# Graph attention: spatial and channel softmax mixing, ELU, gated blend

A Trainium2 kernel in raw Bass, and a series of changes to it. Each change is traced through the code, then its result is given.

The kernel splits each of 16 images into four quarters and runs 64 steps as a software pipeline: in slot `t` the engines work on steps `t`, `t - 1`, `t - 2` and `t - 3` and prepare image `b + 1`. The sync queue loads quarters of `x`, builds the channel-shifted copies `near` and stores results; the tensor queue makes projections, scores, transposes, the Gram band and the attention sums in `z`. The scalar queue moves PSUM results and computes exponentials, the vector queue does maxima, normalisation, channel mixing and the ELU, and the gpsimd queue blends with `x`. Hand-overs between queues, and several within one queue, are ordered by counting semaphores, by a direct wait or through a chain of waits. PSUM has eight banks in use: `xp`, `score`, `et`, `gb` and four `z` banks, two per step parity.

## The reference

~~~python
import numpy as np
import jax
import jax.numpy as jnp
def _softmax(x, axis=-1):
    return jax.nn.softmax(x, axis=axis)
def _gelu(x):
    return jax.nn.gelu(x, approximate=True)
def _silu(x):
    return jax.nn.silu(x)
def _sigmoid(x):
    return jax.nn.sigmoid(x)
def _layernorm(x, axis=-1, eps=1e-5):
    m = jnp.mean(x, axis=axis, keepdims=True)
    v = jnp.var(x, axis=axis, keepdims=True)
    return (x - m) / jnp.sqrt(v + eps)
def _scatter_add(tgt, idx, src, axis=0):
    return tgt.at[idx].add(src)
def _segment_sum(src, seg, n):
    return jax.ops.segment_sum(src, seg, n)
kernel_name = 'mk_conv_seq_d1_conv_nchw256_f40d03'
def setup_inputs(seed: int = 0):
    np.random.seed(seed)
    _w = jnp.asarray
    def _rec_inputs():
        import jax
        import jax.numpy as jnp
        _gk = jax.random.key(seed)
        x = 7.22e-05 + 1 * jax.random.normal(jax.random.fold_in(_gk, 1), (16, 256, 64, 32), jnp.float32)
        return x
    x = _rec_inputs()
    def _L0_conv_setup():
        import jax, jax.numpy as jnp
        import numpy as np
        B, C, H, W = (16, 256, 64, 32)
        HID = C // 8
        NEG = -9000000000000000.0
        def _spatial_adj(h, w):
            ii, jj = np.meshgrid(np.arange(h), np.arange(w), indexing='ij')
            pi, pj = (ii.reshape(-1), jj.reshape(-1))
            di = np.abs(pi[:, None] - pi[None, :])
            dj = np.abs(pj[:, None] - pj[None, :])
            return (di <= 1) & (dj <= 1) & ~((di == 0) & (dj == 0))
        def _channel_adj(c):
            i = np.arange(c)
            return np.abs(i[:, None] - i[None, :]) == 1
        def _bn_relu(y, g, b, m, v):
            inv = g / jnp.sqrt(v + 1e-05)
            return jax.nn.relu(y * inv[:, None, None] + (b - m * inv)[:, None, None])
        key = jax.random.key(seed)
        ks = jax.random.split(key, 12)
        return {'x': jax.random.normal(ks[0], (B, C, H, W), dtype=jnp.float32), 'wa': jax.random.normal(ks[1], (HID, C), dtype=jnp.float32) * 0.05, 'ga': jax.random.uniform(ks[2], (HID,), dtype=jnp.float32) + 0.5, 'ba': jax.random.normal(ks[3], (HID,), dtype=jnp.float32) * 0.1, 'ma': jnp.zeros((HID,), dtype=jnp.float32), 'va': jnp.ones((HID,), dtype=jnp.float32), 'ws': jax.random.normal(ks[4], (HID, C), dtype=jnp.float32) * 0.05, 'gs': jax.random.uniform(ks[5], (HID,), dtype=jnp.float32) + 0.5, 'bs': jax.random.normal(ks[6], (HID,), dtype=jnp.float32) * 0.1, 'ms': jnp.zeros((HID,), dtype=jnp.float32), 'vs': jnp.ones((HID,), dtype=jnp.float32), 'gama': jax.random.uniform(ks[7], (1,), dtype=jnp.float32)}
    _L0_conv_all = _L0_conv_setup()
    _L0_conv_in = {k: v for k, v in _L0_conv_all.items() if k in ('wa', 'ga', 'ba', 'ma', 'va', 'ws', 'gs', 'bs', 'ms', 'vs', 'gama', )}
    del _L0_conv_all
    return {
        "x": x,
        "L0_conv_wa": _L0_conv_in["wa"],
        "L0_conv_ga": _L0_conv_in["ga"],
        "L0_conv_ba": _L0_conv_in["ba"],
        "L0_conv_ma": _L0_conv_in["ma"],
        "L0_conv_va": _L0_conv_in["va"],
        "L0_conv_ws": _L0_conv_in["ws"],
        "L0_conv_gs": _L0_conv_in["gs"],
        "L0_conv_bs": _L0_conv_in["bs"],
        "L0_conv_ms": _L0_conv_in["ms"],
        "L0_conv_vs": _L0_conv_in["vs"],
        "L0_conv_gama": _L0_conv_in["gama"],
    }
def reference(x, L0_conv_wa, L0_conv_ga, L0_conv_ba, L0_conv_ma, L0_conv_va, L0_conv_ws, L0_conv_gs, L0_conv_bs, L0_conv_ms, L0_conv_vs, L0_conv_gama):
    import jax
    import jax.numpy as jnp
    def _L0_conv_ref(x, wa, ga, ba, ma, va, ws, gs, bs, ms, vs, gama):
        import jax, jax.numpy as jnp
        import numpy as np
        B, C, H, W = (16, 256, 64, 32)
        HID = C // 8
        NEG = -9000000000000000.0
        def _spatial_adj(h, w):
            ii, jj = np.meshgrid(np.arange(h), np.arange(w), indexing='ij')
            pi, pj = (ii.reshape(-1), jj.reshape(-1))
            di = np.abs(pi[:, None] - pi[None, :])
            dj = np.abs(pj[:, None] - pj[None, :])
            return (di <= 1) & (dj <= 1) & ~((di == 0) & (dj == 0))
        def _channel_adj(c):
            i = np.arange(c)
            return np.abs(i[:, None] - i[None, :]) == 1
        def _bn_relu(y, g, b, m, v):
            inv = g / jnp.sqrt(v + 1e-05)
            return jax.nn.relu(y * inv[:, None, None] + (b - m * inv)[:, None, None])
        b, c, h, w = x.shape
        n = h * w
        adj = jnp.asarray(_spatial_adj(h, w))
        cadj = jnp.asarray(_channel_adj(c))
        alpha = _bn_relu(jnp.einsum('bchw,oc->bohw', x, wa), ga, ba, ma, va)
        sigma = _bn_relu(jnp.einsum('bchw,oc->bohw', x, ws), gs, bs, ms, vs)
        xf = x.reshape(b, c, n)
        af = alpha.reshape(b, -1, n)
        sf = sigma.reshape(b, -1, n)
        att = jnp.einsum('bkn,bkm->bnm', af, sf)
        att = jax.nn.softmax(jnp.where(adj, att, NEG), axis=2)
        h_s = jnp.einsum('bnm,bcm->bcn', att, xf).reshape(b, c, h, w)
        Gc = jnp.einsum('bcn,bdn->bcd', xf, xf)
        catt = jax.nn.softmax(jnp.where(cadj, Gc, NEG), axis=2)
        h_p = jnp.einsum('bcd,bdn->bcn', catt, xf).reshape(b, c, h, w)
        h_prime = jax.nn.elu(h_s + h_p)
        return (1.0 - gama) * x + gama * h_prime
    def _gn(v, G=32, eps=1e-5):
        B_, C_, H_, W_ = v.shape
        g = v.reshape(B_, G, C_ // G, H_, W_)
        m = jnp.mean(g, axis=(2, 3, 4), keepdims=True)
        s = jnp.var(g, axis=(2, 3, 4), keepdims=True)
        return ((g - m) / jnp.sqrt(s + eps)).reshape(v.shape)
    def _ln_c(v, eps=1e-6):
        m = jnp.mean(v, axis=1, keepdims=True)
        s = jnp.var(v, axis=1, keepdims=True)
        return (v - m) / jnp.sqrt(s + eps)
    def _ln_t(v, eps=1e-5):
        m = jnp.mean(v, axis=-1, keepdims=True)
        s = jnp.var(v, axis=-1, keepdims=True)
        return (v - m) / jnp.sqrt(s + eps)
    def _to_tokens(v):
        B_, C_, H_, W_ = v.shape
        return v.reshape(B_, C_, H_ * W_).transpose(0, 2, 1)
    def _from_tokens(t, like):
        B_, C_, H_, W_ = like.shape
        return t.transpose(0, 2, 1).reshape(B_, C_, H_, W_)
    x = _L0_conv_ref(x, L0_conv_wa, L0_conv_ga, L0_conv_ba, L0_conv_ma, L0_conv_va, L0_conv_ws, L0_conv_gs, L0_conv_bs, L0_conv_ms, L0_conv_vs, L0_conv_gama)
    return x
_drawn_inputs = setup_inputs
def setup_inputs(seed=0):
    import zlib
    import numpy as np
    out = dict(_drawn_inputs(seed))
    spreads = {'L0_conv_ma': (0.0, 0.1),
     'L0_conv_va': (1.0, 0.6),
     'L0_conv_ms': (0.0, 0.3),
     'L0_conv_vs': (1.0, 0.594)}
    factors = {}
    for name, (base, spread) in spreads.items():
        noise = np.random.default_rng([zlib.crc32(name.encode()), seed]).standard_normal(out[name].shape)
        drawn = base * np.exp(spread * noise) if base else spread * noise
        out[name] = jnp.asarray(drawn.astype(out[name].dtype))
    for name, factor in factors.items():
        out[name] = (out[name] * factor).astype(out[name].dtype)
    return out
~~~

## The kernel

This version passes the check below.

~~~python
from contextlib import ExitStack
import concourse.bass as bass
from concourse import mybir
B, C, H, W = 16, 256, 64, 32
HID = C // 8
P = 128
HALF = C // P
N = H * W
QUARTERS = P // HID
QR = H // QUARTERS
QN = QR * W
WIN = 4 * W
KEYS = WIN // 2
GROUPS = N // WIN
GQ = GROUPS // QUARTERS
STEPS = B * QUARTERS
XBUFS = 3
BLENDS = 4
NEG = -9000000000000000.0
BAND = HID + 1
SHIFT = 64
EDGE, HALO = 128, 384
SPREAD = 112
NEARS = 4 * 16
C_ID, C_DOWN = 0, P
C_BAND = 2 * P
C_END = C_BAND + 3 * BAND
C_MASK = C_END + 4
MASKS = 6 * WIN
C_ALL = C_MASK + MASKS
V_GAMA, V_ONE, V_MINUS = 8, 9, 10
def graph_attention(nc, x, w_t, vectors, constants, out):
    fp32, bf16 = mybir.dt.float32, mybir.dt.bfloat16
    ALU = mybir.AluOpType
    ACT = mybir.ActivationFunctionType
    AX = mybir.AxisListType
    x_img = x.rearrange("b (p h) r w -> b p h (r w)", h=HALF)
    out_img = out.rearrange("b (p h) r w -> b p h (r w)", h=HALF)
    ctx = ExitStack()
    with ctx:
        def sb(name, shape, dt=fp32):
            return ctx.enter_context(nc.sbuf_tensor(name, shape, dt))
        def bank(name):
            return ctx.enter_context(nc.psum_tensor(name, [P, 512], fp32))
        def sem(name):
            return ctx.enter_context(nc.semaphore(name))
        xs = [sb(f"x{j}", [P, HALF, N + 2 * W]) for j in range(XBUFS)]
        near = [sb(f"near{j}", [P, HALF, N]) for j in range(2)]
        upper = [sb(f"upper{j}", [P, GROUPS + 1, C]) for j in range(2)]
        const = sb("const", [P, C_ALL])
        ident_b = sb("ident_b", [P, P], bf16)
        mask_b = sb("mask_b", [P, MASKS], bf16)
        wt = sb("wt", [P, HALF, 2 * HID])
        vec = sb("vec", [P, 11])
        bn = sb("bn", [P, 8, 2])
        mix = sb("mix", [P, 2])
        query = [sb(f"query{j}", [P, QN]) for j in range(2)]
        key = [sb(f"key{j}", [P, QN + 2 * W]) for j in range(2)]
        neg_max = [sb(f"neg_max{i}", [P, GQ]) for i in range(2)]
        row_sum = [sb(f"row_sum{i}", [P, GQ]) for i in range(2)]
        row_inv = [sb(f"row_inv{i}", [P, GQ]) for i in range(2)]
        probs = [sb(f"probs{i}", [P, GQ, WIN]) for i in range(2)]
        probs_t = [sb(f"probs_t{i}", [P, GQ * P]) for i in range(2)]
        band = sb("band", [P, 3, BAND])
        gram = sb("gram", [P, 3])
        gram_e = sb("gram_e", [P, 2, 2])
        pair_max = sb("pair_max", [P, 2])
        gram_d = sb("gram_d", [P, 2, 2])
        gram_x = sb("gram_x", [P, 2, 2])
        pair_sum = sb("pair_sum", [P, 2])
        pair_inv = sb("pair_inv", [P, 2])
        catt = sb("catt", [P, 2, 2])
        elu = [sb(f"elu{i}", [P, HALF, QN]) for i in range(2)]
        blend = [sb(f"blend{i}", [P, HALF, QN]) for i in range(BLENDS)]
        xp = bank("xp")
        score = bank("score")
        et = bank("et")
        gb = bank("gb")
        z = [[bank(f"z{i}{h}") for h in range(HALF)] for i in range(2)]
        const_in = sem("const_in")
        ident_in = sem("ident_in")
        x_in = [[sem(f"x_in{j}{q}") for q in range(QUARTERS)] for j in range(XBUFS)]
        near_in = [[sem(f"near_in{j}{q}") for q in range(QUARTERS)] for j in range(2)]
        stored = [sem(f"stored{i}") for i in range(BLENDS)]
        pads_done = sem("pads_done")
        near_zero = sem("near_zero")
        casts_done = sem("casts_done")
        bn_step = sem("bn_step")
        bn_var = sem("bn_var")
        bn_root = sem("bn_root")
        bn_done = sem("bn_done")
        z_open = sem("z_open")
        xt_done = sem("xt_done")
        xt_out = sem("xt_out")
        query_done = sem("query_done")
        query_out = sem("query_out")
        key_done = sem("key_done")
        key_out = sem("key_out")
        halo_done = sem("halo_done")
        halo_out = sem("halo_out")
        score_done = sem("score_done")
        max_done = sem("max_done")
        exp_done = sem("exp_done")
        inv_done = sem("inv_done")
        norm_done = sem("norm_done")
        pt_done = sem("pt_done")
        pt_out = sem("pt_out")
        gram_done = sem("gram_done")
        gram_step = sem("gram_step")
        gram_side = sem("gram_side")
        shift_done = sem("shift_done")
        gram_ready = sem("gram_ready")
        gram_exp = sem("gram_exp")
        catt_done = sem("catt_done")
        product_done = sem("product_done")
        mix_done = sem("mix_done")
        z_half = sem("z_half")
        z_done = sem("z_done")
        ez_done = sem("ez_done")
        elu_done = sem("elu_done")
        gama_done = sem("gama_done")
        keep_done = sem("keep_done")
        blend_done = sem("blend_done")
        block = ctx.enter_context(nc.Block())
        ident = const[:, C_ID:C_ID + P]
        slots = range(-QUARTERS, STEPS + 3)
        def real(s):
            return 0 <= s < STEPS
        def cols(q):
            return slice(W + q * QN, W + (q + 1) * QN)
        @block.sync
        def _(sp):
            def load_x(b, q):
                if b >= XBUFS:
                    s = (b - XBUFS) * QUARTERS + q
                    sp.wait_ge(halo_done, b - XBUFS + 1)
                    sp.wait_ge(product_done, 2 * s + 2)
                    sp.wait_ge(keep_done, s + 1)
                    sp.wait_ge(near_in[(b - XBUFS) % 2][q], NEARS * ((b - XBUFS) // 2 + 1))
                sp.dma_start(xs[b % XBUFS][:, :, cols(q)], x_img[b][:, :, q * QN:(q + 1) * QN])\
                    .then_inc(x_in[b % XBUFS][q], 16)
            def build_near(b, q):
                sp.wait_ge(x_in[b % XBUFS][q], 16 * (b // XBUFS + 1))
                if b >= 2:
                    sp.wait_ge(mix_done, 2 * ((b - 2) * QUARTERS + q) + 2)
                j, signal = b % 2, near_in[b % 2][q]
                xb = xs[b % XBUFS]
                for lo, hi in ((0, SPREAD), (SPREAD, P - 1)):
                    sp.dma_start(near[j][lo + 1:hi + 1, 0, q * QN:(q + 1) * QN], xb[lo:hi, 1, cols(q)]).then_inc(signal, 16)
                    sp.dma_start(near[j][lo:hi, 1, q * QN:(q + 1) * QN], xb[lo + 1:hi + 1, 0, cols(q)]).then_inc(signal, 16)
            def store(s):
                sp.wait_ge(blend_done, s + 1)
                q = s % QUARTERS
                sp.dma_start(out_img[s // QUARTERS, :, :, q * QN:(q + 1) * QN], blend[s % BLENDS][:, :, :])\
                    .then_inc(stored[s % BLENDS], 16)
            sp.dma_start(const[:, 0:C_BAND], constants[:, 0:C_BAND]).then_inc(ident_in, 16)
            load_x(0, 0)
            sp.dma_start(vec[:, :], vectors).then_inc(const_in, 16)
            sp.dma_start(wt[:, :, :], w_t).then_inc(const_in, 16)
            for q in range(1, QUARTERS):
                load_x(0, q)
            sp.dma_start(const[:, C_BAND:], constants[:, C_BAND:]).then_inc(const_in, 16)
            sp.wait_ge(near_zero, 2)
            for t in slots:
                b, q = t // QUARTERS, t % QUARTERS
                if b + 2 < B:
                    load_x(b + 2, q)
                if b + 1 < B:
                    build_near(b + 1, q)
                if real(t - 3):
                    store(t - 3)
            for i in range(BLENDS):
                sp.wait_ge(stored[i], 16 * (STEPS // BLENDS))
        @block.gpsimd
        def _(pool):
            def keep_x(s):
                b, q = s // QUARTERS, s % QUARTERS
                if s == 0:
                    pool.wait_ge(bn_var, 1)
                pool.wait_ge(x_in[b % XBUFS][q], 16 * (b // XBUFS + 1))
                if s >= BLENDS:
                    pool.wait_ge(stored[s % BLENDS], 16 * (s // BLENDS))
                nc.gpsimd.tensor_scalar(blend[s % BLENDS][:, :, :], xs[b % XBUFS][:, :, cols(q)], mix[:, 0:1], mix[:, 1:2],
                                        ALU.mult, ALU.add).then_inc(keep_done, 1)
            def add_elu(s):
                pool.wait_ge(keep_done, s + 1)
                pool.wait_ge(gama_done, s + 1)
                nc.gpsimd.tensor_tensor(blend[s % BLENDS][:, :, :], elu[s % 2][:, :, :], blend[s % BLENDS][:, :, :],
                                        ALU.add).then_inc(blend_done, 1)
            for j in range(XBUFS):
                nc.gpsimd.memset(xs[j][:, :, 0:W], 0.0).then_inc(pads_done, 1)
                nc.gpsimd.memset(xs[j][:, :, W + N:], 0.0).then_inc(pads_done, 1)
            for j in range(2):
                nc.gpsimd.memset(near[j][:, :, :], 0.0).then_inc(near_zero, 1)
            for t in slots:
                if real(t - 1):
                    keep_x(t - 1)
                if real(t - 3):
                    add_elu(t - 3)
        @block.scalar
        def _(act):
            def move_xt(b, q, i):
                g = GQ * q + 2 * i
                act.wait_ge(xt_done, 2 * QUARTERS * b + 2 * q + i + 1)
                if b >= 2:
                    act.wait_ge(z_done, (b - 2) * QUARTERS + q + 1)
                nc.scalar.activation(upper[b % 2][:, g:g + 2, :], xp[:, :].rearrange("p (v c) -> p v c", v=2),
                                     ACT.Copy).then_inc(xt_out, 1)
            def move_query(b):
                act.wait_ge(query_done, b + 1)
                nc.scalar.activation(query[b % 2][:, :], gb[:, :], ACT.Relu, bias=bn[:, 7, 0:1], scale=bn[:, 6, 0:1])\
                    .then_inc(query_out, 1)
            def move_key(b):
                act.wait_ge(key_done, b + 1)
                nc.scalar.activation(key[b % 2][:, W:W + QN], gb[:, :], ACT.Relu, bias=bn[:, 7, 1:2],
                                     scale=bn[:, 6, 1:2]).then_inc(key_out, 1)
            def move_halo(b):
                act.wait_ge(halo_done, b + 1)
                nc.scalar.activation(key[b % 2][:, :].rearrange("p (r w) -> p r w", w=W)[:, 0:QR + 2:QR + 1, :],
                                     gb[:, HALO:HALO + 2 * W].rearrange("p (r w) -> p r w", w=W), ACT.Relu,
                                     bias=bn[:, 7, 1:2], scale=bn[:, 6, 1:2]).then_inc(halo_out, 1)
                if b >= 2:
                    act.wait_ge(z_done, (b - 1) * QUARTERS)
                nc.scalar.activation(upper[b % 2][0:KEYS, GROUPS, :], gb[0:KEYS, EDGE:EDGE + C], ACT.Copy)\
                    .then_inc(halo_out, 1)
            def exp_scores(s):
                act.wait_ge(max_done, s + 1)
                if s >= 2:
                    act.wait_ge(pt_done, s - 1)
                for v in range(GQ):
                    last = nc.scalar.activation(probs[s % 2][:, v, :], score[:, v * WIN:(v + 1) * WIN], ACT.Exp,
                                                bias=neg_max[s % 2][:, v:v + 1], accum_out=row_sum[s % 2][:, v:v + 1])
                last.then_inc(exp_done, 1)
            def exp_gram(b):
                act.wait_ge(gram_ready, b + 1)
                nc.scalar.activation(gram_x[:, :, :], gram_d[:, :, :], ACT.Exp).then_inc(gram_exp, 1)
            def weigh_own(s, h):
                b, q = s // QUARTERS, s % QUARTERS
                act.wait_ge(catt_done, b + 1)
                if s < 2:
                    act.wait_ge(z_open, 1)
                if s >= 2:
                    act.wait_ge(elu_done, 2 * (s - 2) + h + 1)
                nc.scalar.activation(z[s % 2][h][:, :], xs[b % XBUFS][:, 1 - h, cols(q)], ACT.Identity,
                                     scale=catt[:, h, 1 - h:2 - h], bias=vec[:, V_ONE:V_ONE + 1]).then_inc(product_done, 1)
            def exp_z(s, h):
                act.wait_ge(z_done, s + 1)
                if s >= 2:
                    act.wait_ge(blend_done, s - 1)
                nc.scalar.activation(elu[s % 2][:, h, :], z[s % 2][h][:, :], ACT.Exp, bias=vec[:, V_MINUS:V_MINUS + 1])\
                    .then_inc(ez_done, 1)
            def times_gama(s):
                act.wait_ge(elu_done, 2 * s + 2)
                nc.scalar.activation(elu[s % 2][:, :, :], elu[s % 2][:, :, :], ACT.Identity,
                                     scale=vec[:, V_GAMA:V_GAMA + 1]).then_inc(gama_done, 1)
            act.wait_ge(bn_var, 1)
            nc.scalar.activation(bn[:, 1, :], bn[:, 0, :], ACT.Sqrt).then_inc(bn_root, 1)
            act.wait_ge(bn_done, 1)
            for t in slots:
                b, q = t // QUARTERS, t % QUARTERS
                if b + 1 < B:
                    move_xt(b + 1, q, 0)
                for h in range(HALF):
                    if real(t - 3):
                        exp_z(t - 3, h)
                if real(t):
                    exp_scores(t)
                if b + 1 < B:
                    move_xt(b + 1, q, 1)
                if q == 1 and 0 <= b < B:
                    exp_gram(b)
                if q == 2 and b + 1 < B:
                    move_query(b + 1)
                if q == 3 and b + 1 < B:
                    move_key(b + 1)
                for h in range(HALF):
                    if real(t - 1):
                        weigh_own(t - 1, h)
                if real(t - 3):
                    times_gama(t - 3)
                if q == 3 and b + 1 < B:
                    move_halo(b + 1)
        @block.vector
        def _(dve):
            steps = [0]
            def chain(ins):
                steps[0] += 1
                ins.then_inc(bn_step, 1)
                dve.wait_ge(bn_step, steps[0])
            gram_steps = [0]
            def then(ins):
                gram_steps[0] += 1
                ins.then_inc(gram_step, 1)
                dve.wait_ge(gram_step, gram_steps[0])
            def maxima(s):
                dve.wait_ge(score_done, s + 1)
                nc.vector.reduce_max(neg_max[s % 2][:, :], score[:, :].rearrange("p (v m) -> p v m", m=WIN), AX.X,
                                     negate=True).then_inc(max_done, 1)
            def normalise(s):
                dve.wait_ge(exp_done, s + 1)
                nc.vector.reciprocal(row_inv[s % 2][:, :], row_sum[s % 2][:, :]).then_inc(inv_done, 1)
                dve.wait_ge(inv_done, s + 1)
                nc.vector.tensor_tensor(probs[s % 2][:, :, :], probs[s % 2][:, :, :],
                                        row_inv[s % 2][:, :].unsqueeze(2).to_broadcast([P, GQ, WIN]),
                                        ALU.mult).then_inc(norm_done, 1)
            def move_probs(s):
                dve.wait_ge(pt_done, s + 1)
                if s >= 2:
                    dve.wait_ge(z_done, s - 1)
                nc.vector.tensor_copy(probs_t[s % 2][:, :], et[:, :]).then_inc(pt_out, 1)
            def mix_channels(s, h):
                b, q = s // QUARTERS, s % QUARTERS
                dve.wait_ge(near_in[b % 2][q], NEARS * (b // 2 + 1))
                dve.wait_ge(product_done, 2 * s + h + 1)
                zh = z[s % 2][h]
                nc.vector.scalar_tensor_tensor(zh[:, :], near[b % 2][:, h, q * QN:(q + 1) * QN], catt[:, h, h:h + 1],
                                               zh[:, :], ALU.mult, ALU.add).then_inc(mix_done, 1)
            def elu_out(s, h):
                dve.wait_ge(ez_done, 2 * s + h + 1)
                nc.vector.scalar_tensor_tensor(elu[s % 2][:, h, :], elu[s % 2][:, h, :], 1.0, z[s % 2][h][:, :],
                                               ALU.min, ALU.max).then_inc(elu_done, 1)
            def gram_pick(b):
                dve.wait_ge(gram_done, b + 1)
                then(nc.vector.tensor_tensor(band[:, :, :], const[:, C_BAND:C_BAND + 3 * BAND]
                                             .rearrange("p (l k) -> p l k", l=3),
                                             gb[:, 0:BAND].unsqueeze(1).to_broadcast([P, 3, BAND]),
                                             ALU.mult))
                nc.vector.reduce_sum(gram[:, :], band[:, :, :], AX.X).then_inc(gram_side, 1)
            def gram_softmax_in(b):
                dve.wait_ge(gram_side, b + 1)
                flat = gram_e[:, :, :].rearrange("p s l -> p (s l)")
                nc.vector.tensor_tensor(flat[:, 0:3], gram[:, :], const[:, C_END:C_END + 3], ALU.add)
                dve.wait_ge(shift_done, b + 1)
                then(nc.vector.tensor_tensor(flat[:, 3:4], gb[:, SHIFT:SHIFT + 1], const[:, C_END + 3:C_END + 4],
                                             ALU.add))
                then(nc.vector.reduce_max(pair_max[:, :], gram_e[:, :, :], AX.X))
                nc.vector.tensor_tensor(gram_d[:, :, :], gram_e[:, :, :],
                                        pair_max[:, :].unsqueeze(2).to_broadcast([P, 2, 2]),
                                        ALU.subtract).then_inc(gram_ready, 1)
            def gram_softmax_out(b):
                dve.wait_ge(gram_exp, b + 1)
                then(nc.vector.reduce_sum(pair_sum[:, :], gram_x[:, :, :], AX.X))
                then(nc.vector.reciprocal(pair_inv[:, :], pair_sum[:, :]))
                nc.vector.tensor_tensor(catt[:, :, :], gram_x[:, :, :],
                                        pair_inv[:, :].unsqueeze(2).to_broadcast([P, 2, 2]),
                                        ALU.mult).then_inc(catt_done, 1)
            dve.wait_ge(ident_in, 16)
            nc.vector.tensor_copy(ident_b[:, :], ident).then_inc(casts_done, 1)
            dve.wait_ge(const_in, 48)
            nc.vector.tensor_copy(mask_b[:, :], const[:, C_MASK:C_MASK + MASKS]).then_inc(casts_done, 1)
            part = vec[:, 0:8].rearrange("p (s n) -> p n s", s=2)
            chain(nc.vector.tensor_scalar(bn[:, 0, :], part[:, 3, :], 1e-5, None, ALU.add))
            nc.vector.tensor_scalar(mix[:, 0:1], vec[:, 8:9], -1.0, 1.0, ALU.mult, ALU.add)
            nc.vector.tensor_scalar(mix[:, 1:2], vec[:, 8:9], -1.0, None, ALU.mult).then_inc(bn_var, 1)
            dve.wait_ge(bn_root, 1)
            chain(nc.vector.reciprocal(bn[:, 2, :], bn[:, 1, :]))
            chain(nc.vector.tensor_tensor(bn[:, 3, :], bn[:, 0, :], bn[:, 2, :], ALU.mult))
            chain(nc.vector.tensor_tensor(bn[:, 4, :], bn[:, 1, :], bn[:, 3, :], ALU.add))
            chain(nc.vector.tensor_scalar(bn[:, 3, :], bn[:, 4, :], 0.5, None, ALU.mult))
            chain(nc.vector.reciprocal(bn[:, 5, :], bn[:, 3, :]))
            chain(nc.vector.tensor_tensor(bn[:, 6, :], part[:, 0, :], bn[:, 5, :], ALU.mult))
            chain(nc.vector.tensor_tensor(bn[:, 2, :], part[:, 2, :], bn[:, 6, :], ALU.mult))
            nc.vector.tensor_tensor(bn[:, 7, :], part[:, 1, :], bn[:, 2, :], ALU.subtract).then_inc(bn_done, 1)
            for t in slots:
                b, q = t // QUARTERS, t % QUARTERS
                if q == 1 and 0 <= b < B:
                    gram_softmax_in(b)
                if real(t):
                    maxima(t)
                for h in range(HALF):
                    if real(t - 3):
                        elu_out(t - 3, h)
                if q == 1 and 0 <= b < B:
                    gram_softmax_out(b)
                if real(t):
                    normalise(t)
                if q == 0 and 0 <= b < B:
                    gram_pick(b)
                if real(t - 1):
                    move_probs(t - 1)
                for h in range(HALF):
                    if real(t - 1):
                        mix_channels(t - 1, h)
        @block.tensor
        def _(pe):
            def mm(o, l, r, start, stop, **kw):
                return nc.tensor.matmul(o, l, r, start=start, stop=stop, skip_group_check=True, **kw)
            def transpose_x(b, q, i):
                xb = xs[b % XBUFS]
                pe.wait_ge(x_in[b % XBUFS][q], 16 * (b // XBUFS + 1))
                if b + q + i > 0:
                    pe.wait_ge(xt_out, 2 * QUARTERS * b + 2 * q + i)
                for v in range(2):
                    at0 = (GQ * q + 2 * i + v) * WIN
                    for h in range(HALF):
                        last = nc.tensor.transpose(xp[:, v * C + h * P:v * C + (h + 1) * P], xb[:, h, at0:at0 + WIN], ident)
                last.then_inc(xt_done, 1)
            def project(b, weights, signal):
                xb = xs[b % XBUFS]
                for h in range(HALF):
                    for q in range(QUARTERS):
                        last = mm(gb[q * HID:(q + 1) * HID, :], wt[:, h, weights], xb[:, h, cols(q)],
                                  h == 0, h == HALF - 1, tile_position=(0, q * HID))
                last.then_inc(signal, 1)
            def project_query(b):
                pe.wait_ge(x_in[b % XBUFS][QUARTERS - 1], 16 * (b // XBUFS + 1))
                if b > 0:
                    pe.wait_ge(gram_ready, b)
                project(b, slice(0, HID), query_done)
            def project_key(b):
                pe.wait_ge(query_out, b + 1)
                project(b, slice(HID, 2 * HID), key_done)
            def edges(b):
                xb = xs[b % XBUFS]
                pe.wait_ge(key_out, b + 1)
                for h in range(HALF):
                    nc.tensor.transpose(gb[0:KEYS, EDGE + h * P:EDGE + (h + 1) * P],
                                        xb[:, h, GROUPS * WIN:GROUPS * WIN + KEYS], ident)
                for h in range(HALF):
                    rows = xb[:, h, :].rearrange("p (r w) -> p r w", w=W)
                    for q in range(QUARTERS):
                        last = mm(gb[q * HID:(q + 1) * HID, HALO:HALO + 2 * W], wt[:, h, HID:],
                                  rows[:, q * QR:q * QR + QR + 2:QR + 1, :],
                                  h == 0, h == HALF - 1, tile_position=(0, q * HID))
                last.then_inc(halo_done, 1)
            def gram_band(b):
                pe.wait_ge(xt_out, 2 * QUARTERS * (b + 1))
                pe.wait_ge(halo_out, 2 * (b + 1))
                for g in range(GROUPS + 1):
                    k = P if g < GROUPS else KEYS
                    for blk in range(P // HID):
                        mine, other = blk * HID, P + blk * HID - 1
                        last = mm(gb[mine:mine + HID, 0:BAND], upper[b % 2][0:k, g, mine:mine + HID],
                                  upper[b % 2][0:k, g, other:other + BAND], g == 0, g == GROUPS, tile_position=(0, mine))
                last.then_inc(gram_done, 1)
            def shift_gram(b):
                pe.wait_ge(gram_side, b + 1)
                mm(gb[:, SHIFT:SHIFT + 1], const[:, C_DOWN:C_DOWN + P], gram[:, 0:1], True, True)\
                    .then_inc(shift_done, 1)
            def scores(s):
                b, q = s // QUARTERS, s % QUARTERS
                pe.wait_ge(halo_out, 2 * (b + 1))
                if s > 0:
                    pe.wait_ge(exp_done, s)
                m0 = (q > 0) * WIN + (q == QUARTERS - 1) * WIN
                mm(score[:, :], ident_b[:, :], mask_b[:, m0:m0 + GQ * WIN], True, False)
                rows = slice(q * HID, (q + 1) * HID)
                for v in range(GQ):
                    k0 = v * WIN
                    own = query[b % 2][rows, k0:k0 + KEYS]
                    low = query[b % 2][rows, k0 + KEYS:k0 + WIN]
                    mm(score[0:64, k0:k0 + WIN], own, key[b % 2][rows, k0:k0 + WIN],
                       False, True, tile_position=(q * HID, 0))
                    mm(score[64:P, k0:k0 + KEYS], low, key[b % 2][rows, k0 + WIN:k0 + WIN + KEYS],
                       False, True, tile_position=(q * HID, 64))
                    last = mm(score[64:P, k0 + KEYS:k0 + WIN], low, key[b % 2][rows, k0 + KEYS:k0 + WIN],
                              False, True, tile_position=(q * HID, 64))
                last.then_inc(score_done, 1)
            def transpose_probs(s):
                pe.wait_ge(norm_done, s + 1)
                if s > 0:
                    pe.wait_ge(pt_out, s)
                for v in range(GQ):
                    last = nc.tensor.transpose(et[:, v * P:(v + 1) * P], probs[s % 2][:, v, :], ident)
                last.then_inc(pt_done, 1)
            def z_sums(s, phase):
                b, q = s // QUARTERS, s % QUARTERS
                if phase == 0:
                    pe.wait_ge(pt_out, s + 1)
                    pe.wait_ge(mix_done, 2 * s + 2)
                else:
                    pe.wait_ge(z_half, s + 1)
                up, pt = upper[b % 2], probs_t[s % 2]
                def add(row, h, g, lo, hi):
                    return mm(z[s % 2][h][:, lo:hi], up[row:row + KEYS, GQ * q + g, h * P:(h + 1) * P],
                              pt[row:row + KEYS, lo:hi], False, True, tile_position=(row, 0))
                even, odd = phase, 1 - phase
                add(0, even, 0, 0, KEYS)
                for g in range(GQ):
                    add(64, odd, g, g * WIN, (g + 1) * WIN)
                    last = add(0, even, g + 1, g * WIN + KEYS, min((g + 1) * WIN + KEYS, QN))
                last.then_inc(z_done if phase else z_half, 1)
            pe.wait_ge(ident_in, 16)
            pe.wait_ge(pads_done, 2 * XBUFS)
            for t in slots:
                b, q = t // QUARTERS, t % QUARTERS
                if b + 1 < B:
                    transpose_x(b + 1, q, 0)
                if t == 0:
                    pe.wait_ge(casts_done, 2)
                    for i in range(2):
                        for h in range(HALF):
                            last = mm(z[i][h][:, :], ident_b[:, :], mask_b[:, 0:QN], True, True)
                    last.then_inc(z_open, 1)
                if q == 0 and real(t - 2):
                    z_sums(t - 2, 0)
                if real(t):
                    scores(t)
                if q == 0 and 0 <= b < B:
                    gram_band(b)
                if q > 0 and real(t - 2):
                    z_sums(t - 2, 0)
                if b + 1 < B:
                    transpose_x(b + 1, q, 1)
                if real(t - 1):
                    transpose_probs(t - 1)
                if q == 2 and b + 1 < B:
                    if b < 0:
                        pe.wait_ge(const_in, 48)
                    project_query(b + 1)
                if q == 3 and b + 1 < B:
                    project_key(b + 1)
                if real(t - 2):
                    z_sums(t - 2, 1)
                if q == 0 and 0 <= b < B:
                    shift_gram(b)
                if q == 3 and b + 1 < B:
                    edges(b + 1)
def shape_constants():
    import numpy as np
    const = np.zeros((P, C_ALL), np.float32)
    i = np.arange(P)
    const[i, C_ID + i] = 1.0
    const[i[1:], C_DOWN + i[:-1]] = 1.0
    const[i, C_BAND + i % HID] = 1.0
    const[0, C_BAND] = 0.0
    for n in range(1, 3):
        const[i, C_BAND + n * BAND + i % HID + 1] = 1.0
    const[0, C_END] = NEG
    const[P - 1, C_END + 3] = NEG
    kind, query_row, query_col = i // KEYS, (i // W) % 2 + 1, i % W
    key_row, key_col = np.arange(WIN) // W, np.arange(WIN) % W
    key_row = (key_row + 2 * kind[:, None]) % 4
    di = abs(query_row[:, None] - key_row)
    dj = abs(query_col[:, None] - key_col)
    near = (di <= 1) & (dj <= 1) & ~((di == 0) & (dj == 0))
    for n in range(6):
        inside = np.ones((P, WIN), bool)
        if n == 0:
            inside &= ~((kind[:, None] == 0) & (key_row == 0))
        if n == 5:
            inside &= ~((kind[:, None] == 1) & (key_row == 3))
        const[:, C_MASK + n * WIN:C_MASK + (n + 1) * WIN] = np.where(near & inside, 0.0, NEG)
    return const
def kernel(**inputs):
    import numpy as np
    import concourse.bacc as bacc
    from concourse.bass_utils import run_bass_kernel_spmd
    a = {name.replace("L0_conv_", ""): np.asarray(v) for name, v in inputs.items()}
    w_t = np.concatenate([a["wa"], a["ws"]], axis=0).T.reshape(P, HALF, 2 * HID)
    norms = np.stack([a[n + s] for s in "as" for n in "gbmv"], axis=1)
    vectors = np.concatenate([np.tile(norms, (QUARTERS, 1)), np.tile(a["gama"].reshape(1, 1), (P, 1)),
                              np.tile(np.array([[1.0, -1.0]], np.float32), (P, 1))], axis=1)
    arrays = {"x_dram": a["x"], "w_dram": w_t, "vectors_dram": vectors, "constants_dram": shape_constants()}
    arrays = {name: np.ascontiguousarray(v) for name, v in arrays.items()}
    nc = bacc.Bacc("TRN2", target_bir_lowering=False, num_devices=1)
    args = [nc.dram_tensor(name, v.shape, mybir.dt.from_np(v.dtype), kind="ExternalInput").ap()
            for name, v in arrays.items()]
    out = nc.dram_tensor("out_dram", (B, C, H, W), mybir.dt.float32, kind="ExternalOutput").ap()
    graph_attention(nc, *args, out)
    result = run_bass_kernel_spmd(nc, [arrays], core_ids=[0])
    return result.results[0]["out_dram"]
~~~

## The check

Each version is built for the chip and then run in the instruction-level simulator with its race detector on. The run must end, and the outputs must be finite and agree with the reference within bounds. A version can fail by a data race (a PSUM bank conflict among them), a semaphore race, a deadlock, NaN or inf, wrong values, a read of memory that it has not written, or a refusal by the build. The simulator fills memory that was never written with NaN and refuses most reads of bytes that still belong to an earlier tile.

## Change 1, to the kernel above

~~~diff
--- before.py
+++ after.py
@@ -273,6 +273,16 @@
                     move_query(b + 1)
                 if q == 3 and b + 1 < B:
                     move_key(b + 1)
+                if real(t - 3):
+                    times_gama(t - 3)
+                if q == 1 and 0 <= b < B:
+                    exp_gram(b)
+                if real(t):
+                    exp_scores(t)
+                if b + 1 < B:
+                    move_xt(b + 1, q, 1)
+                if q == 3 and b + 1 < B:
+                    move_halo(b + 1)
                 for h in range(HALF):
                     if real(t - 1):
                         weigh_own(t - 1, h)
~~~

The scalar loop gains calls of times_gama, exp_gram, exp_scores, move_xt(b + 1, q, 1) and move_halo ahead of weigh_own, and the existing calls stay in place. Two things are to be checked: whether elu[s % 2] is scaled by V_GAMA exactly once before add_elu reads it, and whether exp_scores leaves probs[s % 2] unwritten once exp_done has released normalise(s).

`times_gama(t - 3)` stands twice per slot, and both calls wait for the same `elu_done` count, so from slot 3 `elu[s % 2]` is scaled twice. `exp_scores(t)` also stands twice: the first call raises `exp_done`, which for `t` of 0 releases `normalise(t)`, while the second finds `max_done` and `pt_done` already met and rewrites `probs[t % 2]`. That begins in slot 0. Neither place holds, yet an earlier slot already breaks.

In slot -4, with `b + 1` and `q` both 0, the calls between the two `move_xt(b + 1, q, 1)` are off. `g` is 2, so each call writes `upper[0]` at groups 2 and 3 from `xp`. Each waits for `xt_done` at 2, which the tensor queue reaches once; neither waits for `xt_out`, which marks the first write as done. Back-to-back ACTIVATEs overlap on this engine, so the two writes of the same bytes are unordered. A chip suffers too: the first call brings `xt_out` to 2, which lets `transpose_x(0, 1, 0)` overwrite `xp` while the second call reads it.

Verdict: it fails with a data race.

Result: the version failed with a data race.

~~~text
RaceCondition: Single-core race (core 0)
WRITE(upper0) without proper synchronization with prior op WRITE(upper0) which is Activation instruction #3, but this WRITE is only synchronized with Activation instructions through #2.
Prior Instruction I-1236 : ACT Activation wait:S[xt_done]>=2 out=[dt.float32@upper0_set+512:[[4352, 128], [1, 512]]] in=[dt.float32@xp_set:[[512, 128], [1, 512]], 0, 1, 0] func=ActivationFunctionType.Copy  update:S[xt_out]++1
Current Instruction I-1238 : ACT Activation wait:S[xt_done]>=2 out=[dt.float32@upper0_set+512:[[4352, 128], [1, 512]]] in=[dt.float32@xp_set:[[512, 128], [1, 512]], 0, 1, 0] func=ActivationFunctionType.Copy  update:S[xt_out]++1
~~~

## Change 2, to the kernel above

~~~diff
--- before.py
+++ after.py
@@ -114,7 +114,6 @@
         catt_done = sem("catt_done")
         product_done = sem("product_done")
         mix_done = sem("mix_done")
-        z_half = sem("z_half")
         z_done = sem("z_done")
         ez_done = sem("ez_done")
         elu_done = sem("elu_done")
@@ -468,8 +467,6 @@
                 if phase == 0:
                     pe.wait_ge(pt_out, s + 1)
                     pe.wait_ge(mix_done, 2 * s + 2)
-                else:
-                    pe.wait_ge(z_half, s + 1)
                 up, pt = upper[b % 2], probs_t[s % 2]
                 def add(row, h, g, lo, hi):
                     return mm(z[s % 2][h][:, lo:hi], up[row:row + KEYS, GQ * q + g, h * P:(h + 1) * P],
@@ -479,7 +476,8 @@
                 for g in range(GQ):
                     add(64, odd, g, g * WIN, (g + 1) * WIN)
                     last = add(0, even, g + 1, g * WIN + KEYS, min((g + 1) * WIN + KEYS, QN))
-                last.then_inc(z_done if phase else z_half, 1)
+                if phase == 1:
+                    last.then_inc(z_done, 1)
             pe.wait_ge(ident_in, 16)
             pe.wait_ge(pads_done, 2 * XBUFS)
             for t in slots:
~~~

The semaphore z_half is removed with its phase 1 wait and phase 0 increment, and z_sums increments only z_done, in phase 1. Two things are to be checked: whether phase 1 matmuls from one row tile reach a z[s % 2] bank only after phase 0 matmuls from the other row tile finish there, and whether z_done covers both phases before exp_z reads.

The line `even, odd = phase, 1 - phase` makes phase 0 write `z[s % 2][1]` from row tile 64, and phase 1 write that bank from row tile 0, starting with `add(0, even, 0, 0, KEYS)`. For step 0 both phases run in slot 2. Between them stand `transpose_x(1, 2, 1)`, `transpose_probs(1)` and `project_query(1)`, whose waits are on `x_in`, `xt_out`, `norm_done`, `pt_out` and `gram_ready`. All those counts come from work that does not follow phase 0, and phase 0 now increments nothing.

The Trainium skill's page "PSUM — Partial Sum Buffer" says that different row tiles cannot access one bank at the same time and that software must synchronise them. Both writes cover all 128 partitions, hence the same quadrants. Row tile 0's write to `z[0][1]` is thus unordered against row tile 64's.

`z_done` sits on the last phase 1 matmul, and matmuls complete in program order, so `exp_z` does start after both phases. What it reads comes from writes that no wait orders.

Verdict: it fails with a data race.

Result: the version failed with a data race.

~~~text
PsumBankConflict: PSUM bank conflict (core 0): PE WRITE(z01) and the earlier PE WRITE(z01) both use PSUM bank 5, partitions 0-31, and nothing orders them: the earlier instruction is PE instruction #202 and engine PE is only synchronized with PE instructions through #181. PSUM collision: two Tensor Engine matmuls from different row tiles (stationary operands at SBUF partitions 64 and 0, tiling mode 64x128) write the same PSUM bank quadrant (partitions 0-127 and 0-127) without ordering. The PE array runs different row tiles of one tiling mode concurrently; on trn2 this is NRT error 1004 (PSUM_COLLISION) at 4 or more fp32 columns per matmul and silently wrong sums at 1-2 columns. Order the two with a semaphore wait, or put them on different banks. (neuron-cc's scheduler fences such pairs, in a pass concourse does not run; Tile serializes the accesses to each PSUM bank.)
[cut]
~~~

## Change 3, to the kernel above

~~~diff
--- before.py
+++ after.py
@@ -247,7 +247,7 @@
                 act.wait_ge(z_done, s + 1)
                 if s >= 2:
                     act.wait_ge(blend_done, s - 1)
-                nc.scalar.activation(elu[s % 2][:, h, :], z[s % 2][h][:, :], ACT.Exp, bias=vec[:, V_MINUS:V_MINUS + 1])\
+                nc.scalar.activation(elu[s % 2][:, h, :], z[s % 2][h][:, :], ACT.Exp, bias=-1.0)\
                     .then_inc(ez_done, 1)
             def times_gama(s):
                 act.wait_ge(elu_done, 2 * s + 2)
~~~

The Exp activation in exp_z takes its bias as the Python number -1.0 in place of the per-partition column vec[:, V_MINUS:V_MINUS + 1]. Two things are to be checked: whether the build can supply -1.0 as the bias of an Exp activation without a buffer from the kernel, and whether elu still receives exp(z - 1), matching the V_ONE offset that weigh_own puts into z.

`exp_z` reads `z[s % 2][h]`, writes `elu[s % 2][:, h, :]` and gives the bias as a number. The Trainium skill's page "ScalarE: Activation LUTs" states that the instruction carries scale and bias either as immediates or as per-partition `[128,1]` operands. -1.0 is exact in fp32, so the instruction itself supplies it and no kernel buffer is needed. The waits on `z_done` and `blend_done` are untouched, and `ez_done` still rises by two per step for the `2 * s + h + 1` that `elu_out` awaits. One read of `vec` disappears, which removes an operand and adds none to order.

The host tiles `[[1.0, -1.0]]` over 128 rows into columns 9 and 10, so `V_MINUS` held -1.0 in every partition: the same bias. `weigh_own` adds 1.0 through `V_ONE`, so with `z` equal to v + 1 the result is exp(v). `elu_out` then forms max(min(exp(v), 1), v + 1), which is ELU plus one, and `mix[:, 1:2]` of minus gama cancels that one after `times_gama`.

Verdict: it passes the check.

Result: the version passed the check.
